# A change to a kernel

A Trainium2 kernel in Tile for eight cores. Each change is traced through the code before it is run; then its result is given, and at the end why.

## The inputs

From the reference program:

~~~python
kernel_name = 'mk_decoder_preln_d1_seqx_r2_d578eb'
~~~

The reference program's inputs, by name, type and shape, before any split over the cores:

~~~text
x: bfloat16 [8, 512, 512]
ctx_1024: bfloat16 [8, 512, 512]
L0_attn_W_attn: bfloat16 [512, 1536]
L0_attn_b_attn: bfloat16 [1536]
L0_attn_W_proj: bfloat16 [512, 512]
L0_attn_b_proj: bfloat16 [512]
L0_attn_q_gamma: bfloat16 [32]
L0_attn_q_beta: bfloat16 [32]
L0_attn_k_gamma: bfloat16 [32]
L0_attn_k_beta: bfloat16 [32]
L0_xattn_Wq: bfloat16 [512, 512]
L0_xattn_bq: bfloat16 [512]
L0_xattn_Wk: bfloat16 [512, 512]
L0_xattn_bk: bfloat16 [512]
L0_xattn_Wv: bfloat16 [512, 512]
L0_xattn_bv: bfloat16 [512]
L0_xattn_Wo: bfloat16 [512, 512]
L0_xattn_bo: bfloat16 [512]
L0_ffn_w_gate: bfloat16 [2048, 512]
L0_ffn_w_up: bfloat16 [2048, 512]
L0_ffn_w_down: bfloat16 [512, 2048]
~~~

## The kernel

This version passes the check below. Lines that stand in the diff are not repeated here, as marked.

~~~python
import contextlib
import concourse.bass as bass
import concourse.tile as tile
from concourse import mybir
DT = mybir.dt
F32, BF16, FP16 = DT.float32, DT.bfloat16, DT.float16
ALU = mybir.AluOpType
AF = mybir.ActivationFunctionType
AX = mybir.AxisListType
MESH = ("core_a", "core_b", "hbm")
P, T, D, H, HD, INNER = 128, 512, 512, 16, 32, 2048
NT = T // P
NC = D // P
UH = 4
NU = NT * H // UH
UT = H // UH
NCH = 8
EPS = 1e-5
NEG = -1e30
CAUSAL = -1e9
SCALE = HD ** -0.5
GROUPS = [list(range(8))]
def input_shard_spec():
    return {
        "x": (MESH, None, None),
        "ctx_1024": (MESH, None, None),
        "L0_ffn_w_gate": (MESH, None),
        "L0_ffn_w_up": (MESH, None),
        "L0_ffn_w_down": (None, MESH),
    }
def kernel(tc, ins, outs):
    nc = tc.nc
    out = outs[0]
    V, S, G, PE = nc.vector, nc.scalar, nc.gpsimd, nc.tensor
    with contextlib.ExitStack() as es:
        cp = es.enter_context(tc.sbuf_pool(name="const", bufs=1))
        wp = es.enter_context(tc.sbuf_pool(name="work", bufs=2))
        sp = es.enter_context(tc.sbuf_pool(name="small", bufs=4))
        ps_o = es.enter_context(tc.psum_pool(name="ps_o", bufs=1))
        pro_stack = contextlib.ExitStack()
        pro = pro_stack.enter_context(tc.sbuf_pool(name="pro", bufs=1))
        ps_pro = pro_stack.enter_context(tc.psum_pool(name="ps_pro", bufs=7))
        mode = ["pro"]
        banks = {}
        turn = [0]
        def pm(shape, dtype=F32):
            if mode[0] == "pro":
                return ps_pro.tile(shape, dtype, name="p")
            if mode[0] == "main":
                return banks["m"].tile(shape, dtype, name="m")
            turn[0] += 1
            nm = "ambem"[turn[0] % 5]
            return banks[nm].tile(shape, dtype, name=nm)
# ... lines 54 to 63 stand in the diff
            nc.scalar.dma_start(out=wattn[:, c], in_=war[:, c])
        nc.sync.dma_start(out=x_sb[:, 2:4], in_=xr[:, 2:4])
        rvec = {}
        for n, w in (("L0_attn_b_attn", 3 * D), ("L0_attn_q_gamma", HD), ("L0_attn_q_beta", HD), ("L0_attn_k_gamma", HD),
                     ("L0_attn_k_beta", HD), ("L0_xattn_bk", D), ("L0_xattn_bv", D), ("L0_xattn_bq", D),
                     ("L0_attn_b_proj", D), ("L0_xattn_bo", D)):
            rvec[n] = cp.tile([1, w], BF16, name="row" + n)
        small = list(rvec)
        def load_rows(names):
            for n in names:
                nc.sync.dma_start(out=rvec[n][:], in_=ins[n][:].unsqueeze(0))
        load_rows(small[0:5])
        ctxT = pro.tile([P, NC, T], BF16, name="ctxT")
        nc.sync.dma_start_transpose(out=ctxT[:], in_=ins["ctx_1024"][0])
        wT = {}
        for n in ("Wk", "Wv", "Wq", "Wo"):
            wT[n] = (pro if n in ("Wk", "Wv") else cp).tile([P, NC, D], BF16, name="wT" + n)
        for n in ("Wk", "Wv"):
            nc.sync.dma_start_transpose(out=wT[n][:], in_=ins["L0_xattn_" + n][:, :])
        load_rows(small[5:])
        wproj = cp.tile([P, NC, D], BF16, name="wproj")
        nc.sync.dma_start(out=wproj[:], in_=ins["L0_attn_W_proj"][:, :].rearrange("(c p) o -> p c o", p=P))
        nc.sync.dma_start_transpose(out=wT["Wq"][:], in_=ins["L0_xattn_Wq"][:, :])
        wl = pro.tile([P, 3, 1024], BF16, name="wl")
        nc.sync.dma_start_transpose(out=wl[:, 0].rearrange("p (c o) -> p c o", c=NC), in_=ins["L0_ffn_w_gate"][:, :])
        nc.sync.dma_start_transpose(out=wl[:, 1].rearrange("p (c o) -> p c o", c=NC), in_=ins["L0_ffn_w_up"][:, :])
        nc.sync.dma_start_transpose(out=wl[:, 2].rearrange("p (c o) -> p c o", c=2), in_=ins["L0_ffn_w_down"][:, :])
        nc.sync.dma_start_transpose(out=wT["Wo"][:], in_=ins["L0_xattn_Wo"][:, :])
        def const(shape, dtype, name, value):
            t = cp.tile(shape, dtype, name=name)
            V.memset(t[:], value)
            return t
        neghalf = const([P, 1], F32, "neghalf", -0.5)
        eps_col = const([P, 1], F32, "eps_col", EPS)
        magic = const([P, 1], F32, "magic", -1536.0)
        ident = const([P, P], BF16, "ident", 0.0)
        G.affine_select(out=ident[:], in_=ident[:], compare_op=ALU.not_equal, fill=1.0, base=0, pattern=[[-1, P]], channel_multiplier=1)
        cmask = const([P, P], BF16, "cmask", 0.0)
        G.affine_select(out=cmask[:], in_=cmask[:], compare_op=ALU.is_ge, fill=CAUSAL, base=0, pattern=[[-1, P]], channel_multiplier=1)
        hmask = const([P, 4], F32, "hmask", 1.0)
        G.affine_select(out=hmask[:], in_=hmask[:], compare_op=ALU.is_ge, fill=0.0, base=0, pattern=[[-HD, 4]], channel_multiplier=1)
        G.affine_select(out=hmask[:], in_=hmask[:], compare_op=ALU.is_ge, fill=0.0, base=HD - 1, pattern=[[HD, 4]], channel_multiplier=-1)
        ones_row = const([1, P], BF16, "ones_row", 1.0)
        ones_bf = const([P, P], BF16, "ones_bf", 1.0)
        ones_f = const([P, P], F32, "ones_f", 1.0)
        blk = const([P, P], BF16, "blk", 1.0 / HD)
        V.tensor_tensor(blk[:].rearrange("p (a b) -> p a b", a=4), blk[:].rearrange("p (a b) -> p a b", a=4),
                        hmask[:].unsqueeze(2).to_broadcast([P, 4, HD]), ALU.mult)
        cen = cp.tile([P, P], BF16, name="cen")
        V.tensor_tensor(cen[:], ident[:], blk[:], ALU.subtract)
        ident16 = cp.tile([P, P], FP16, name="ident16")
        V.tensor_copy(ident16[:], ident[:])
# ... lines 116 to 131 stand in the diff
                for c in range(4):
                    PE.transpose(pt[:, c], src[:, (a + c) * P:(a + c + 1) * P], ident[:])
                S.copy(dst[:, a:a + 4], pt[:])
        def transpose_q(dst, src, n):
            for a in range(0, n, 4):
                pt = pm([P, 4, P], FP16)
                for c in range(4):
# ... lines 139 to 181 stand in the diff
            if b < 4:
# ... lines 183 to 227 stand in the diff
            PE.matmul(pt[:, 0:3], ones_f[:], tot[:, 0:3], start=True, stop=True)
# ... lines 229 to 238 stand in the diff
                cc.wait_inc(cc.sems[0], 16, acquire=[wall[:]])
        x1s, xqs, x2s, osb, selfo = {}, {}, {}, {}, {}
        outr = out.rearrange("r (t p) d -> t p r d", p=P)
        obank = ps_o.tile([P, 3, UH, HD + 1], F32, name="obank")
        def normalize(o, o_ps):
            rec = sp.tile([P, UH, 1], F32, name="rec")
            V.reciprocal(rec[:], o_ps[:, :, HD:HD + 1])
            V.tensor_tensor(o, o_ps[:, :, 0:HD], rec[:].to_broadcast([P, UH, HD]), ALU.mult)
        ov = {}
        def out_transpose(key, o):
            ov[key] = wp.tile([P, NC, P], BF16, name="oT")
            transpose_tile(ov[key][:], o[:].rearrange("p h d -> p (h d)"), NC)
        def out_project(key, w, brow):
            pp = pm([P, D])
            for c in range(NC):
# ... lines 254 to 271 stand in the diff
            if h == 0:
                selfo[i] = wp.tile([P, H, HD], BF16, name="o"), sp.tile([P, H], F32, name="mx")
            s = pm([P, T])
            PE.matmul(s[:, 0:nk * P], qT[:, h // 4, i * P:nk * P], kpad[:, h, 0:nk * P], start=True, stop=False)
            PE.matmul(s[:, i * P:nk * P], ident[:], cmask[:], start=False, stop=True)
            sv[i, h] = s
        def self_max(i, h):
            nk = i + 1
            s, mx = sv[i, h], selfo[i][1]
            V.tensor_reduce(mx[:, h:h + 1], s[:, 0:nk * P], AX.X, ALU.max)
            dg = wp.tile([P, P], BF16, name="dg", bufs=4)
            G.tensor_scalar(dg[:], ident[:], mx[:, h:h + 1], -1.0, ALU.mult, ALU.mult)
            sv[i, h] = dg
        def self_exp(i, h):
            nk = i + 1
            dg = sv[i, h]
            st = pd()
            for j in range(nk):
                PE.matmul(st[:, j], kpad[:, h, j * P:(j + 1) * P], qT[:, h // 4, i * P:nk * P], start=True, stop=False)
                PE.matmul(st[:, j], ones_bf[:], dg[:], start=False, stop=j != i)
                if j == i:
                    PE.matmul(st[:, j], cmask[:], ident[:], start=False, stop=True)
            pT = wp.tile([P, 4, P], BF16, name="pTs", bufs=3)
            S.activation(pT[:, 0:nk], st[:, 0:nk], AF.Exp)
            sv[i, h] = pT
# ... lines 297 to 306 stand in the diff
            x1s[i] = x1
# ... lines 308 to 314 stand in the diff
            transpose_tile(h2T[:], sv[i][:], NC)
            sv[i] = h2T
        def self_q(i):
            xq = wp.tile([P, 4, P], BF16, name="xq", bufs=3)
            pq = pm([P, 4, P])
            for b in range(4):
                for c in range(NC):
                    PE.matmul(pq[:, b], wT["Wq"][:, c, b * P:(b + 1) * P], sv[i][:, c], start=c == 0, stop=c == NC - 1)
            for b in range(4):
                S.activation(xq[:, b], pq[:, b], AF.Identity, bias=colf[:, 16 + b:17 + b], scale=SCALE)
            xqs[i] = xq
        def self_steps(i):
            return [lambda: out_transpose(("s", i), selfo[i][0]), lambda: out_project(("s", i), wproj, rvec["L0_attn_b_proj"]),
                    lambda: self_ln(i), lambda: self_ln2(i), lambda: self_ln3(i), lambda: self_q(i)]
        N = NT * H
# ... lines 330 to 336 stand in the diff
            ch, rounds = [], []
            if n < N:
                cd = cv["cd", n] = fp.tile([P, NCH * 8], F32, name="cands", bufs=3)
                s = cv.pop(("a", n))
                for c in range(NCH):
                    ch.append(lambda c=c: V.max(cd[:, c * 8:(c + 1) * 8], s[:, c * (T // NCH):(c + 1) * (T // NCH)]))
            u, k = (n - 1) // UH, (n - 1) % UH
            if n > 0:
                if k == 0:
                    tops[u] = fp.tile([P, UH, 3, 8], F32, name="tops", bufs=2)
                pd = cv.pop(("cd", n - 1))
                for r in range(3):
                    rounds.append(lambda r=r: V.max(tops[u][:, k, r], pd[:]))
                    if r < 2:
                        rounds.append(lambda r=r: V.match_replace(pd[:], tops[u][:, k, r], pd[:], NEG))
            for j in range(NCH):
                if j < len(rounds):
                    rounds[j]()
                if j < len(ch):
                    ch[j]()
            if n > 0 and k == UH - 1:
# ... lines 358 to 364 stand in the diff
            cv["pen", n] = pen
        def below_mask(n):
            PE.matmul(cv["b", n][:], ident[:], cv.pop(("pen", n))[:], start=False, stop=True, skip_group_check=True)
        def below_max(n):
            u, k = n // UH, n % UH
            if k == 0:
                y8s[u] = fp.tile([P, UH, 8], F32, name="y8", bufs=2)
            V.max(y8s[u][:, k], cv.pop(("b", n))[:])
            if k == UH - 1:
                oh = wp.tile([P, UH, 8], F32, name="oh")
                V.tensor_tensor(oh[:], cnts[:, u * UH:(u + 1) * UH].unsqueeze(2).to_broadcast([P, UH, 8]), tgt[:], ALU.is_equal)
                V.tensor_tensor(oh[:], oh[:], y8s[u][:], ALU.mult)
                thr[u] = sp.tile([P, UH], F32, name="thr")
# ... lines 378 to 384 stand in the diff
            cv["pen2", n] = pen
        def attend_exp(n):
            h = n % H
            pen = cv.pop(("pen2", n))
            st = pd()
            for j in range(4):
                PE.matmul(st[:, j], xkpad[:, h, j * P:(j + 1) * P], xqs[n // H][:, h // 4], start=True, stop=False)
                PE.matmul(st[:, j], pen[:, j * P:(j + 1) * P], ident[:], start=False, stop=True)
            pT = fp.tile([P, 4, P], BF16, name="pT", bufs=3)
            S.activation(pT[:], st[:], AF.Exp)
            cv["pT", n] = pT
        def attend_pv(n):
            pT = cv.pop(("pT", n))
            for j in range(4):
                PE.matmul(obank[:, 1 + n // UH % 2, n % UH], pT[:, j], xvaug[:, j, n % H], start=j == 0, stop=j == 3)
        def attend_norm(n):
            i, h = n // H, n % H
            if h == 0:
                osb[i] = wp.tile([P, H, HD], BF16, name="ox")
            if n % UH == UH - 1:
                normalize(osb[i][:, h - UH + 1:h + 1], obank[:, 1 + n // UH % 2])
        fst = {}
        def ffn_ln(i):
            x2 = fp.tile([P, D], F32, name="x2", bufs=2)
            V.tensor_tensor(x2[:], ov["x", i][:], x1s[i][:], ALU.add)
# ... lines 410 to 416 stand in the diff
            am = sp.tile([P, 4], F32, name="am")
            V.tensor_reduce(am[:, 0:1], h3[:], AX.X, ALU.max, apply_absolute_value=True)
# ... lines 419 to 427 stand in the diff
            qbT = fp.tile([P, NC, P], BF16, name="qbT")
            transpose_q(qbT[:], fst[i][2][:], NC)
            fst[i][2] = qbT
            fst[i].append(fp.tile([P, INNER], F32, name="gu"))
            fst[i].append(sp.tile([P, 4], F32, name="gmax"))
        def ffn_gate(i, k):
            am, qbT = fst[i][1:3]
# ... lines 435 to 442 stand in the diff
            G.tensor_scalar(th[:], th[:], 1.0, 1.0, ALU.mult, ALU.add)
            G.tensor_tensor(sg[:], th[:], gs[:], ALU.mult)
            fst[i, k] = sg
        def ffn_up(i, k):
            qbT = fst[i][2]
            pu = pm([P, 512])
            for c in range(NC):
                PE.matmul(pu[:], qbT[:, c], wall[:, 2 * k:2 * k + 2, 1, c * 256:(c + 1) * 256], start=c == 0, stop=c == NC - 1)
            fst[i, k] = fst[i, k], pu
        def ffn_glu(i, k):
            sg, pu = fst[i, k]
            am, gu = fst[i][1], fst[i][3]
            V.scalar_tensor_tensor(gu[:, k * 512:(k + 1) * 512], pu[:], am[:, 3:4], sg[:], ALU.mult, ALU.mult)
        def ffn_max(i, k):
            V.tensor_reduce(fst[i][4][:, k:k + 1], fst[i][3][:, k * 512:(k + 1) * 512], AX.X, ALU.max, apply_absolute_value=True)
        def ffn_quant2(i):
            gu, gmax = fst[i][3], fst[i][4]
            am2 = sp.tile([P, 3], F32, name="am2")
            V.tensor_reduce(am2[:, 0:1], gmax[:], AX.X, ALU.max)
            V.tensor_scalar(am2[:, 0:1], am2[:, 0:1], 1e-5, 1.0 / 127, ALU.max, ALU.mult)
# ... lines 463 to 469 stand in the diff
        def ffn_transpose2(i, a):
            transpose_q(fst[i][3][:, a:a + 8], fst[i][2][:, a * P:(a + 8) * P], 8)
        def ffn_down(i, a):
            if a == 0:
                fst[i][4] = pm([P, D])
            pd, gqT = fst[i][4], fst[i][3]
            for c in range(a, a + 4):
                PE.matmul(pd[:], gqT[:, c], wall[:, c // 2, 2, (c % 2) * 512:(c % 2) * 512 + 512], start=c == 0, stop=c == 15)
        def ffn_res(i):
            x3 = wp.tile([P, D], BF16, name="x3")
            V.scalar_tensor_tensor(x3[:], fst[i][4][:], fst[i][1][:, 2:3], fst[i][0][:], ALU.mult, ALU.add)
            fst[i] = x3
        def ffn_gather(i):
            gath = fp.tile([P, 8, D], BF16, name="gath")
            with tc.collective(replica_groups=GROUPS, shared_outs=[gath[:]], sems=1) as cc:
                cc.remote_dma_broadcast_einops(gath[:], fst[i][:], remote_sem=cc.sems[0], repeat="R p f -> S p R f")
                cc.wait_inc(cc.sems[0], 16, acquire=[gath[:]])
            nc.sync.dma_start(out=outr[i], in_=gath[:])
        def ffn_steps(i):
            r = [(0, 50, lambda: out_transpose(("x", i), osb[i])), (1, 50, lambda: out_project(("x", i), wT["Wo"], rvec["L0_xattn_bo"])),
                 (2, 19, lambda: ffn_ln(i)), (3, 19, lambda: ffn_ln2(i)), (4, 19, lambda: ffn_quant(i)), (5, 50, lambda: ffn_transpose(i))]
            for k in range(4):
                r.append((6 + 2 * k, 20, lambda k=k: ffn_gate(i, k)))
                r.append((7 + 2 * k, 20, lambda k=k: ffn_up(i, k)))
                r.append((8 + 2 * k, 19, lambda k=k: ffn_glu(i, k)))
                r.append((8 + 2 * k, 26, lambda k=k: ffn_max(i, k)))
            r += [(15, 35, lambda: ffn_quant2(i)), (16, 50, lambda: ffn_transpose2(i, 0)), (17, 50, lambda: ffn_transpose2(i, 8))]
# ... lines 497 to 512 stand in the diff
        for nm, n in (("a", 1), ("b", 2), ("e", 1), ("d", 1), ("m", 2)):
            banks[nm] = es.enter_context(tc.psum_pool(name="ps_" + nm, bufs=n, reuse_waits="tile"))
        LB, LA = 5, 10
        ev = [[] for _ in range(N + 60)]
        def at(slot, order, f):
            ev[slot].append((order, len(ev[slot]), f))
        scores("a", 0)
        for n in range(N + 1):
            at(n, 16, lambda n=n: cand(n))
        for n in range(N):
            if n + 1 < N:
                at(n, 31, lambda n=n: scores("a", n + 1))
            sb = n + LB if n < N - UH else N + 1 + (n - N + UH) // 2
            at(sb, 5.5, lambda n=n: scores("b", n))
            at(sb, 5.5, lambda n=n: below_sign(n))
            at(sb + 1, 4, lambda n=n: below_mask(n))
            at(sb + 1, 18, lambda n=n: below_max(n))
            sa = n + LA
            if n >= N - 2 * UH:
                sa = N + 3 + (n - N + 2 * UH) // 2
            at(sa, 5, lambda n=n: scores("e", n))
            at(sa, 5, lambda n=n: attend_mask(n))
            at(sa + 1, 6, lambda n=n: attend_exp(n))
            at(sa + 2, 7, lambda n=n: attend_pv(n))
            at(sa + 2, 48, lambda n=n: attend_norm(n))
# ... lines 538 to 544 stand in the diff
            at(t + 1, 34, lambda i=i, h=h: self_exp(i, h))
            at(t + 2, 7.5, lambda i=i, h=h: self_pv(i, h))
            at(t + 2, 7.5 if i == 1 else 48, lambda i=i, h=h: self_norm(i, h))
            if h == H - 1:
                for j, f in enumerate(self_steps(i)):
                    at(t + 2 + j, 19 if j in (2, 3) else 50, f)
# ... lines 551 to 561 stand in the diff
~~~

## The check

Each version is built for the chip and then run in the instruction-level simulator with its race detector on. The run must end, and the outputs must be finite and agree with the reference within bounds. A version can fail by a data race, a semaphore race, a deadlock, NaN or inf, wrong values, a read of memory that it has not written, or a refusal by the build. The simulator fills memory that was never written with NaN and refuses most reads of bytes that still belong to an earlier tile. Tile gives a tile its slot at its first write; tiles of one tag take their slots in the order in which the code first writes them, while other ready work may be reordered; a deadlock over slots is found when the kernel is built.

## Change 1, to the kernel above

~~~diff
--- before.py
+++ after.py
@@ -54,10 +54,14 @@
         def pd():
             if mode[0] == "pro":
                 return ps_pro.tile([P, 4, P], F32, name="p")
-            return banks["d"].tile([P, 4, P], F32, name="d")
+            if mode[0] == "tail":
+                turn[0] += 1
+            nm = "d" if mode[0] == "main" else "db"[turn[0] % 2]
+            return banks[nm].tile([P, 4, P], F32, name=nm)
         x_sb = cp.tile([P, NT, D], BF16, name="x_sb")
         xr = ins["x"][0].rearrange("(t p) d -> p t d", p=P)
-        nc.sync.dma_start(out=x_sb[:, 0:2], in_=xr[:, 0:2])
+        nc.sync.dma_start(out=x_sb[:, 0], in_=xr[:, 0])
+        nc.sync.dma_start(out=x_sb[:, 1], in_=xr[:, 1])
         wattn = pro.tile([P, NC, 3 * D], BF16, name="wattn")
         war = ins["L0_attn_W_attn"][:, :].rearrange("(c p) o -> p c o", p=P)
         for c in range(NC):
@@ -116,16 +120,6 @@
         tgt = cp.tile([P, UH, 8], F32, name="tgt")
         for j in range(8):
             V.memset(tgt[:, :, j:j + 1], float(2 * (31 - j) - T - 1))
-        def ln_stats(src):
-            st = sp.tile([P, 6], F32, name="st")
-            V.bn_stats(st[:], src)
-            mv = sp.tile([P, 2], F32, name="mv")
-            V.bn_aggr(mv[:], st[:])
-            rs = sp.tile([P, 2], F32, name="rs")
-            V.tensor_scalar(rs[:, 0:1], mv[:, 1:2], EPS, None, ALU.add)
-            G.tensor_tensor(rs[:, 0:1], rs[:, 0:1], neghalf[:], ALU.pow)
-            V.tensor_scalar(rs[:, 1:2], mv[:, 0:1], rs[:, 0:1], -1.0, ALU.mult, ALU.mult)
-            return rs
         def transpose_tile(dst, src, n):
             for a in range(0, n, 4):
                 pt = pm([P, 4, P], BF16)
@@ -139,43 +133,68 @@
                     PE.transpose(pt[:, c], src[:, (a + c) * P:(a + c + 1) * P], ident16[:])
                 S.activation(dst[:, a:a + 4], pt[:], AF.Identity, bias=magic[:])
         hT = pro.tile([P, NC, T], BF16, name="hT")
-        for t in range(NT):
-            rs = ln_stats(x_sb[:, t])
+        ln1 = {}
+        def ln_mean_var(src):
+            st = sp.tile([P, 6], F32, name="st")
+            V.bn_stats(st[:], src)
+            mv = sp.tile([P, 2], F32, name="mv")
+            V.bn_aggr(mv[:], st[:])
+            rs = sp.tile([P, 2], F32, name="rs")
+            V.tensor_scalar(rs[:, 0:1], mv[:, 1:2], EPS, None, ALU.add)
+            G.tensor_tensor(rs[:, 0:1], rs[:, 0:1], neghalf[:], ALU.pow)
+            return mv, rs
+        def ln_apply(eng, dst, src, mv, rs):
+            V.tensor_scalar(rs[:, 1:2], mv[:, 0:1], rs[:, 0:1], -1.0, ALU.mult, ALU.mult)
+            eng.tensor_scalar(dst, src, rs[:, 0:1], rs[:, 1:2], ALU.mult, ALU.add)
+        def ln1_stats(t):
+            ln1[t] = ln_mean_var(x_sb[:, t])
+        def ln1_out(t):
             h = wp.tile([P, D], BF16, name="h")
-            V.tensor_scalar(h[:], x_sb[:, t], rs[:, 0:1], rs[:, 1:2], ALU.mult, ALU.add)
+            ln_apply(V, h[:], x_sb[:, t], *ln1[t])
             transpose_tile(hT[:, :, t * P:(t + 1) * P], h[:], NC)
-        pc0 = pm([P, 20])
-        def column(j, row):
-            PE.matmul(pc0[:, j:j + 1], row, ones_row[0:1, 0:1], start=True, stop=True)
-        for j in range(8):
-            column(j, rvec["L0_attn_b_attn"][:, j * P:(j + 1) * P])
-        for j, n in enumerate(("q_gamma", "q_beta", "k_gamma", "k_beta")):
-            rep = cp.tile([1, 4, HD], BF16, name="rep" + n)
-            V.tensor_copy(rep[:], rvec["L0_attn_" + n][:].unsqueeze(1).to_broadcast([1, 4, HD]))
-            column(8 + j, rep[:].rearrange("p a b -> p (a b)"))
-        for j in range(4):
-            column(12 + j, rvec["L0_xattn_bk"][:, j * P:(j + 1) * P])
-            column(16 + j, rvec["L0_xattn_bq"][:, j * P:(j + 1) * P])
         colf = cp.tile([P, 20], F32, name="colf")
-        V.tensor_copy(colf[:], pc0[:])
-        V.tensor_scalar(colf[:, 8:10], colf[:, 8:10], SCALE, None, ALU.mult)
-        V.tensor_scalar(colf[:, 16:20], colf[:, 16:20], SCALE, None, ALU.mult)
+        def columns(lo, hi):
+            pc0 = pm([P, 20])
+            for j in range(lo, hi):
+                if j < 8:
+                    row = rvec["L0_attn_b_attn"][:, j * P:(j + 1) * P]
+                elif j < 12:
+                    n = ("q_gamma", "q_beta", "k_gamma", "k_beta")[j - 8]
+                    rep = cp.tile([1, 4, HD], BF16, name="rep" + n)
+                    V.tensor_copy(rep[:], rvec["L0_attn_" + n][:].unsqueeze(1).to_broadcast([1, 4, HD]))
+                    row = rep[:].rearrange("p a b -> p (a b)")
+                else:
+                    row = rvec["L0_xattn_bk" if j < 16 else "L0_xattn_bq"][:, (j % 4) * P:(j % 4 + 1) * P]
+                PE.matmul(pc0[:, j:j + 1], row, ones_row[0:1, 0:1], start=True, stop=True)
+            V.tensor_copy(colf[:, lo:hi], pc0[:, lo:hi])
+            for a, b in ((8, 10), (16, 20)):
+                if lo <= a < hi:
+                    V.tensor_scalar(colf[:, a:b], colf[:, a:b], SCALE, None, ALU.mult)
         qT = cp.tile([P, 4, T], BF16, name="qT")
         kpad = cp.tile([P, H, T], BF16, name="kpad")
-        for b in (0, 4, 1, 5, 2, 6, 3, 7):
+        qk = {}
+        def qk_mm(b):
             pq = pm([P, T])
             for c in range(NC):
                 PE.matmul(pq[:], wattn[:, c, b * P:(b + 1) * P], hT[:, c], start=c == 0, stop=c == NC - 1)
             raw = pro.tile([P, T], BF16, name="qraw", bufs=2)
             V.tensor_scalar(raw[:], pq[:], colf[:, b:b + 1], None, ALU.add)
+            qk[b] = raw
+        def qk_cen(b):
             pc = pm([P, T])
-            PE.matmul(pc[:], cen[:], raw[:], start=True, stop=True)
+            PE.matmul(pc[:], cen[:], qk[b][:], start=True, stop=True)
             sq = pro.tile([P, T], BF16, name="sq", bufs=2)
             S.activation(sq[:], pc[:], AF.Square)
+            qk[b] = pc, sq
+        def qk_var(b):
+            pc, sq = qk[b]
             pv = pm([P, T])
             PE.matmul(pv[:], blk[:], sq[:], start=True, stop=True)
             rstd = pro.tile([P, T], F32, name="rstd", bufs=2)
             S.activation(rstd[:], pv[:], AF.Abs_reciprocal_sqrt, bias=eps_col[:])
+            qk[b] = pc, rstd
+        def qk_out(b):
+            pc, rstd = qk.pop(b)
             j = 8 if b < 4 else 10
             qn = pro.tile([P, T], BF16, name="qn", bufs=2)
             V.scalar_tensor_tensor(qn[:], pc[:], colf[:, j:j + 1], rstd[:], ALU.mult, ALU.mult)
@@ -183,45 +202,46 @@
                 V.tensor_scalar(qT[:, b], qn[:], colf[:, j + 1:j + 2], None, ALU.add)
             else:
                 for r in range(4):
-                    G.tensor_scalar(kpad[:, (b - 4) * 4 + r], qn[:], colf[:, j + 1:j + 2], hmask[:, r:r + 1], ALU.add, ALU.mult)
+                    (V, G, G, V)[r].tensor_scalar(kpad[:, (b - 4) * 4 + r], qn[:], colf[:, j + 1:j + 2], hmask[:, r:r + 1], ALU.add, ALU.mult)
         vaug = cp.tile([P, NT, H, HD + 1], BF16, name="vaug")
         G.memset(vaug[:, :, :, HD:HD + 1], 1.0)
-        for t in range(NT):
+        xvaug = cp.tile([P, NT, H, HD + 1], BF16, name="xvaug")
+        G.memset(xvaug[:, :, :, HD:HD + 1], 1.0)
+        xkpad = cp.tile([P, H, T], BF16, name="xkpad")
+        def values(dst, t, src, w, brow):
             pv = pm([P, D])
             for c in range(NC):
-                PE.matmul(pv[:], hT[:, c, t * P:(t + 1) * P], wattn[:, c, 2 * D:], start=c == 0, stop=False)
-            PE.matmul(pv[:], ones_row[:], rvec["L0_attn_b_attn"][:, 2 * D:], start=False, stop=True)
-            S.copy(vaug[:, t, :, 0:HD], pv[:].rearrange("p (h d) -> p h d", h=H))
-        xkpad = cp.tile([P, H, T], BF16, name="xkpad")
-        xvaug = cp.tile([P, NT, H, HD + 1], BF16, name="xvaug")
-        def context_kv():
-            for b in range(4):
-                pk = pm([P, T])
-                for c in range(NC):
-                    PE.matmul(pk[:], wT["Wk"][:, c, b * P:(b + 1) * P], ctxT[:, c], start=c == 0, stop=c == NC - 1)
-                kt = pro.tile([P, T], BF16, name="qn", bufs=2)
-                S.activation(kt[:], pk[:], AF.Identity, bias=colf[:, 12 + b:13 + b])
-                for r in range(4):
-                    V.tensor_scalar(xkpad[:, b * 4 + r], kt[:], hmask[:, r:r + 1], None, ALU.mult)
-            G.memset(xvaug[:, :, :, HD:HD + 1], 1.0)
-            for t in range(NT):
-                pv = pm([P, D])
-                for c in range(NC):
-                    PE.matmul(pv[:], ctxT[:, c, t * P:(t + 1) * P], wT["Wv"][:, c], start=c == 0, stop=False)
-                PE.matmul(pv[:], ones_row[:], rvec["L0_xattn_bv"][:], start=False, stop=True)
-                S.copy(xvaug[:, t, :, 0:HD], pv[:].rearrange("p (h d) -> p h d", h=H))
+                PE.matmul(pv[:], src[:, c, t * P:(t + 1) * P], w[:, c], start=c == 0, stop=False)
+            PE.matmul(pv[:], ones_row[:], brow, start=False, stop=True)
+            S.copy(dst[:, t, :, 0:HD], pv[:].rearrange("p (h d) -> p h d", h=H))
+        def v_self(t):
+            values(vaug, t, hT, wattn[:, :, 2 * D:], rvec["L0_attn_b_attn"][:, 2 * D:])
+        def v_ctx(t):
+            values(xvaug, t, ctxT, wT["Wv"], rvec["L0_xattn_bv"][:])
+        def k_ctx(b):
+            pk = pm([P, T])
+            for c in range(NC):
+                PE.matmul(pk[:], wT["Wk"][:, c, b * P:(b + 1) * P], ctxT[:, c], start=c == 0, stop=c == NC - 1)
+            kt = pro.tile([P, T], BF16, name="kt")
+            S.activation(kt[:], pk[:], AF.Identity, bias=colf[:, 12 + b:13 + b])
+            qk["c", b] = kt
+        def k_ctx_pad(b):
+            kt = qk.pop(("c", b))
+            for r in range(4):
+                V.tensor_scalar(xkpad[:, b * 4 + r], kt[:], hmask[:, r:r + 1], None, ALU.mult)
         wscale = cp.tile([P, 9], F32, name="wscale")
         wall = cp.tile([P, 8, 3, 1024], BF16, name="wall")
-        def ffn_weights():
-            parts = cp.tile([P, 4], F32, name="wparts")
-            V.memset(parts[:], 0.0)
-            for wi in range(3):
-                junk = pro.tile([P, 1024], BF16, name="junk")
-                S.activation(junk[:], wl[:, wi], AF.Abs, accum_out=parts[:, wi:wi + 1])
-            allp = cp.tile([P, 8, 4], F32, name="allp")
+        parts = cp.tile([P, 4], F32, name="wparts")
+        allp = cp.tile([P, 8, 4], F32, name="allp")
+        V.memset(parts[:], 0.0)
+        def w_abs(wi):
+            junk = pro.tile([P, 1024], BF16, name="junk")
+            S.activation(junk[:], wl[:, wi], AF.Abs, accum_out=parts[:, wi:wi + 1])
+        def w_share():
             with tc.collective(replica_groups=GROUPS, shared_outs=[allp[:]], sems=1) as cc:
                 cc.remote_dma_broadcast_einops(allp[:], parts[:], remote_sem=cc.sems[0], repeat="R p f -> S p R f")
                 cc.wait_inc(cc.sems[0], 16, acquire=[allp[:]])
+        def w_scale():
             tot = cp.tile([P, 4], F32, name="wtot")
             V.tensor_reduce(tot[:], allp[:].rearrange("p r f -> p f r"), AX.X, ALU.add)
             pt = pm([P, 4])
@@ -229,10 +249,11 @@
             V.tensor_scalar(wscale[:, 0:3], pt[:, 0:3], 1.0 / (D * INNER), 1e-5, ALU.mult, ALU.max)
             V.tensor_scalar(wscale[:, 3:6], wscale[:, 0:3], 0.5, None, ALU.mult)
             V.tensor_scalar(wscale[:, 6:9], wscale[:, 0:3], -0.5, None, ALU.mult)
-            for wi in range(3):
-                neg = pro.tile([P, 1024], BF16, name="junk")
-                V.tensor_scalar(neg[:], wl[:, wi], wscale[:, 6 + wi:7 + wi], None, ALU.is_lt)
-                V.scalar_tensor_tensor(wl[:, wi], wl[:, wi], wscale[:, 3 + wi:4 + wi], neg[:], ALU.is_gt, ALU.subtract)
+        def w_ternary(wi):
+            neg = pro.tile([P, 1024], BF16, name="junk")
+            V.tensor_scalar(neg[:], wl[:, wi], wscale[:, 6 + wi:7 + wi], None, ALU.is_lt)
+            V.scalar_tensor_tensor(wl[:, wi], wl[:, wi], wscale[:, 3 + wi:4 + wi], neg[:], ALU.is_gt, ALU.subtract)
+        def w_send():
             with tc.collective(replica_groups=GROUPS, shared_outs=[wall[:]], sems=1) as cc:
                 cc.remote_dma_broadcast_einops(wall[:].rearrange("p r a b -> p r (a b)"), wl[:].rearrange("p a b -> p (a b)"),
                                                remote_sem=cc.sems[0], repeat="R p f -> S p R f")
@@ -254,18 +275,6 @@
                 PE.matmul(pp[:], ov[key][:, c], w[:, c], start=c == 0, stop=False)
             PE.matmul(pp[:], ones_row[:], brow[:], start=False, stop=True)
             ov[key] = pp
-        def ln_mean_var(src):
-            st = sp.tile([P, 6], F32, name="st")
-            V.bn_stats(st[:], src)
-            mv = sp.tile([P, 2], F32, name="mv")
-            V.bn_aggr(mv[:], st[:])
-            rs = sp.tile([P, 2], F32, name="rs")
-            V.tensor_scalar(rs[:, 0:1], mv[:, 1:2], EPS, None, ALU.add)
-            G.tensor_tensor(rs[:, 0:1], rs[:, 0:1], neghalf[:], ALU.pow)
-            return mv, rs
-        def ln_apply(dst, src, mv, rs):
-            V.tensor_scalar(rs[:, 1:2], mv[:, 0:1], rs[:, 0:1], -1.0, ALU.mult, ALU.mult)
-            G.tensor_scalar(dst, src, rs[:, 0:1], rs[:, 1:2], ALU.mult, ALU.add)
         sv = {}
         def self_smm(i, h):
             nk = i + 1
@@ -297,10 +306,10 @@
         def self_pv(i, h):
             pT = sv.pop((i, h))
             for j in range(i + 1):
-                PE.matmul(obank[:, 0, h % UH], pT[:, j], vaug[:, j, h], start=j == 0, stop=j == i)
+                PE.matmul(obank[:, int(i == 1), h % UH], pT[:, j], vaug[:, j, h], start=j == 0, stop=j == i)
         def self_norm(i, h):
             if h % UH == UH - 1:
-                normalize(selfo[i][0][:, h - UH + 1:h + 1], obank[:, 0])
+                normalize(selfo[i][0][:, h - UH + 1:h + 1], obank[:, int(i == 1)])
         def self_ln(i):
             x1 = wp.tile([P, D], F32, name="x1", bufs=4)
             V.tensor_tensor(x1[:], ov["s", i][:], x_sb[:, i], ALU.add)
@@ -308,7 +317,7 @@
             sv[i] = ln_mean_var(x1[:])
         def self_ln2(i):
             h2 = wp.tile([P, D], BF16, name="h")
-            ln_apply(h2[:], x1s[i][:], *sv[i])
+            ln_apply(G, h2[:], x1s[i][:], *sv[i])
             sv[i] = h2
         def self_ln3(i):
             h2T = wp.tile([P, NC, P], BF16, name="h2T")
@@ -330,7 +339,8 @@
         negs, y8s, thr, cands, tops, cv = {}, {}, {}, {}, {}, {}
         cnts = cp.tile([P, NT * H], F32, name="cnts")
         def scores(nm, n):
-            s = banks[nm].tile([P, T], F32, name=nm)
+            bank = nm if mode[0] == "main" else "ea"[n % 2]
+            s = banks[bank].tile([P, T], F32, name=bank)
             PE.matmul(s[:], xqs[n // H][:, n % H // 4], xkpad[:, n % H], start=True, stop=True, skip_group_check=True)
             cv[nm, n] = s
         def cand(n):
@@ -358,7 +368,7 @@
                 negs[u] = fp.tile([P, UH, 3, 8], F32, name="negs", bufs=5)
                 V.tensor_scalar(negs[u][:], tops[u][:], -1.0, None, ALU.mult)
         def below_sign(n):
-            sg = fp.tile([P, T], BF16, name="sgn", bufs=3)
+            sg = fp.tile([P, T], BF16, name="sgn", bufs=2)
             S.activation(sg[:], cv["b", n][:], AF.Sign, bias=negs[n // UH][:, n % UH, 2, 7:8], accum_out=cnts[:, n:n + 1])
             pen = fp.tile([P, T], BF16, name="pen", bufs=3)
             G.tensor_scalar(pen[:], sg[:], 1.0, NEG, ALU.add, ALU.mult)
@@ -378,7 +388,7 @@
                 V.tensor_reduce(thr[u][:], oh[:], AX.X, ALU.add)
         def attend_mask(n):
             u, k = n // UH, n % UH
-            lack = fp.tile([P, T], BF16, name="lack", bufs=3)
+            lack = fp.tile([P, T], BF16, name="lack", bufs=2)
             S.activation(lack[:], cv.pop(("e", n))[:], AF.Relu, bias=thr[u][:, k:k + 1], scale=-1.0)
             pen = fp.tile([P, T], BF16, name="pen2", bufs=3)
             G.tensor_scalar(pen[:], lack[:], NEG, negs[u][:, k, 0, 0:1], ALU.mult, ALU.add)
@@ -410,7 +420,7 @@
             fst[i] = [x2, ln_mean_var(x2[:])]
         def ffn_ln2(i):
             h3 = fp.tile([P, D], F32, name="h3")
-            ln_apply(h3[:], fst[i][0][:], *fst[i][1])
+            ln_apply(V if i == NT - 1 else G, h3[:], fst[i][0][:], *fst[i][1])
             fst[i][1] = h3
         def ffn_quant(i):
             h3 = fst[i][1]
@@ -419,9 +429,12 @@
             V.tensor_scalar(am[:, 0:1], am[:, 0:1], 1e-5, 1.0 / 127, ALU.max, ALU.mult)
             V.reciprocal(am[:, 1:2], am[:, 0:1])
             V.tensor_scalar(am[:, 2:3], wscale[:, 0:1], am[:, 0:1], 0.5, ALU.mult, ALU.mult)
-            V.tensor_tensor(am[:, 3:4], wscale[:, 1:2], am[:, 0:1], ALU.mult)
+            if i == NT - 1:
+                V.tensor_scalar(am[:, 3:4], wscale[:, 1:2], am[:, 0:1], am[:, 2:3], ALU.mult, ALU.mult)
+            else:
+                V.tensor_tensor(am[:, 3:4], wscale[:, 1:2], am[:, 0:1], ALU.mult)
             q16 = fp.tile([P, D], FP16, name="q16")
-            G.tensor_scalar(q16[:], h3[:], am[:, 1:2], 1536.0, ALU.mult, ALU.add)
+            (V if i == NT - 1 else G).tensor_scalar(q16[:], h3[:], am[:, 1:2], 1536.0, ALU.mult, ALU.add)
             fst[i][1] = am
             fst[i].append(q16)
         def ffn_transpose(i):
@@ -435,8 +448,13 @@
             pg = pm([P, 512])
             for c in range(NC):
                 PE.matmul(pg[:], qbT[:, c], wall[:, 2 * k:2 * k + 2, 0, c * 256:(c + 1) * 256], start=c == 0, stop=c == NC - 1)
-            th = fp.tile([P, 512], F32, name="th")
+            th = fp.tile([P, 512], F32, name="th", bufs=2)
             S.activation(th[:], pg[:], AF.Tanh, scale=am[:, 2:3])
+            if i == NT - 1:
+                sg = fp.tile([P, 512], F32, name="sg", bufs=2)
+                V.scalar_tensor_tensor(sg[:], th[:], 1.0, pg[:], ALU.add, ALU.mult)
+                fst[i, k] = sg
+                return
             gs = fp.tile([P, 512], F32, name="gs")
             S.activation(gs[:], pg[:], AF.Copy, scale=am[:, 2:3])
             sg = fp.tile([P, 512], F32, name="sg", bufs=2)
@@ -463,7 +481,8 @@
             V.reciprocal(am2[:, 1:2], am2[:, 0:1])
             V.tensor_tensor(am2[:, 2:3], wscale[:, 2:3], am2[:, 0:1], ALU.mult)
             g16 = fp.tile([P, INNER], FP16, name="g16")
-            V.tensor_scalar(g16[:], gu[:], am2[:, 1:2], 1536.0, ALU.mult, ALU.add)
+            for k in range(4):
+                V.tensor_scalar(g16[:, k * 512:(k + 1) * 512], gu[:, k * 512:(k + 1) * 512], am2[:, 1:2], 1536.0, ALU.mult, ALU.add)
             fst[i][1] = am2
             fst[i][2] = g16
             fst[i][3] = fp.tile([P, 16, P], BF16, name="gqT")
@@ -497,16 +516,56 @@
             r += [(18 + a // 4, 20, lambda a=a: ffn_down(i, a)) for a in range(0, 16, 4)]
             r += [(22, 19, lambda: ffn_res(i)), (23, 60, lambda: ffn_gather(i))]
             return r
-        context_kv()
-        ffn_weights()
+        pev = [[] for _ in range(40)]
+        B = (0, 4, 1, 5, 2, 6, 3, 7)
+        def pat(slot, order, f):
+            pev[slot].append((order, len(pev[slot]), f))
+        for t, b in enumerate(B):
+            pat(t, 4, lambda b=b: qk_mm(b))
+            pat(t + 1, 3, lambda b=b: qk_cen(b))
+            pat(t + 1, 6, lambda b=b: qk_var(b))
+            pat(t + 2, 2, lambda b=b: qk_out(b))
+        pat(2, 8, lambda: v_self(0))
+        pat(3, 8, lambda: columns(12, 20))
+        for b in range(4):
+            pat(4 + b, 8, lambda b=b: k_ctx(b))
+            pat(5 + b, 9, lambda b=b: k_ctx_pad(b))
+        for t in range(1, 4):
+            pat(7 + t, 8, lambda t=t: v_self(t))
+        for t in range(4):
+            pat(11 + t, 8, lambda t=t: v_ctx(t))
+        for wi in range(3):
+            pat(10 + 2 * wi, 9, lambda wi=wi: w_abs(wi))
+            pat(20 + wi, 9, lambda wi=wi: w_ternary(wi))
+        pat(15, 9, w_share)
+        pat(19, 9, w_scale)
+        pat(24, 9, w_send)
         for h in range(H):
-            self_smm(0, h)
-            self_max(0, h)
-            self_exp(0, h)
-            self_pv(0, h)
-            self_norm(0, h)
-        for f in self_steps(0):
-            f()
+            for i, t in ((0, 10 + h // 2), (1, 17 + h // 2)):
+                pat(t, 4, lambda i=i, h=h: self_smm(i, h))
+                pat(t, 5, lambda i=i, h=h: self_max(i, h))
+                pat(t + 1, 3, lambda i=i, h=h: self_exp(i, h))
+                pat(t + 2, 2, lambda i=i, h=h: self_pv(i, h))
+                pat(t + 2, 2, lambda i=i, h=h: self_norm(i, h))
+        for j, f in enumerate(self_steps(0)):
+            pat(19 + j, 1, f)
+        ms = es.enter_context(contextlib.ExitStack())
+        ms.enter_context(tc.manual_schedule(engines={mybir.EngineType.PE, mybir.EngineType.Activation, mybir.EngineType.DVE, mybir.EngineType.Pool}))
+        warm = pm([P, P])
+        for _ in range(60):
+            PE.matmul(warm[:], ones_bf[:], ones_bf[:], start=True, stop=True)
+        ln1_stats(0)
+        ln1_stats(1)
+        ln1_out(0)
+        ln1_stats(2)
+        ln1_out(1)
+        ln1_stats(3)
+        ln1_out(2)
+        ln1_out(3)
+        columns(0, 12)
+        for slot in pev:
+            for _, _, f in sorted(slot, key=lambda e: e[:2]):
+                f()
         mode[0] = "main"
         pro_stack.close()
         fp = es.enter_context(tc.sbuf_pool(name="ffn", bufs=1, reuse_waits="tile"))
@@ -538,7 +597,9 @@
             last = sa + 3
         start = {}
         for h in range(H):
-            start[1, h], start[2, h], start[3, h] = h // 2, 8 + h, 24 + h
+            start[2, h], start[3, h] = 2 + h, 20 + h
+        for j, f in enumerate(self_steps(1)):
+            at(j, 19 if j in (2, 3) else 50, f)
         for (i, h), t in start.items():
             at(t, 8, lambda i=i, h=h: self_smm(i, h))
             at(t, 36, lambda i=i, h=h: self_max(i, h))
@@ -551,11 +612,11 @@
         for i in range(NT):
             for t, order, f in ffn_steps(i):
                 at(min(H * i + H - 1 + LA + 3, last) + t, order, f)
-        with tc.manual_schedule(engines={mybir.EngineType.PE, mybir.EngineType.Activation, mybir.EngineType.DVE, mybir.EngineType.Pool}):
-            for slot in range(last):
-                for order, _, f in sorted(ev[slot], key=lambda e: e[:2]):
-                    f()
+        for slot in range(N + 3):
+            for _, _, f in sorted(ev[slot], key=lambda e: e[:2]):
+                f()
+        ms.close()
         mode[0] = "tail"
-        for slot in range(last, len(ev)):
-            for order, _, f in sorted(ev[slot], key=lambda e: e[:2]):
+        for slot in range(N + 3, len(ev)):
+            for _, _, f in sorted(ev[slot], key=lambda e: e[:2]):
                 f()
~~~

### Trace

1. Hunks in order.
- `pd()`: in tail mode it takes bank `d` or `b` by the parity of `turn`, which `pm()` raises too. The x load is split in two.
- `ln_stats` is removed; `ln_mean_var` and `ln_apply(eng, ...)` move up. `ln1_stats`/`ln1_out` use `st`, `mv`, `rs`, `h`.
- `columns(lo, hi)` fills `colf` in two parts.
- The q/k loop is cut into `qk_mm`, `qk_cen`, `qk_var`, `qk_out`; `kpad` is split over V and G.
- `values`, `k_ctx`, `k_ctx_pad` with a new tag `kt` (one slot); `w_*` pieces.
- `self_pv`/`self_norm` use `obank` row 1 for i == 1.
- `scores` uses banks `e`/`a` in the tail; `sgn` and `lack` drop to 2 slots, `th` rises to 2.
- The last token tile's FFN gets V variants; `g16` is written in four pieces.
- A new prologue table `pev`, and manual scheduling over prologue and main.
- The main loop ends at N + 3; self attention for i == 1 moves to the prologue.

2. `colf` columns. `columns(0, 12)` runs before the table and writes 0..11, scaling 8:10. `columns(12, 20)` stands at slot 3, order 8, and scales 16:20. The first reader of column 12 is `k_ctx(0)` at slot 4. Each call copies only `pc0[:, lo:hi]`, the columns its matmuls wrote. Closed.

3. q/k stages. `qk_mm(B[t])` is at slot t, `qk_cen` at t+1 order 3, `qk_var` at t+1 order 6, `qk_out` at t+2 order 2. First trip: b = 0 at slots 0, 1, 1, 2. Last: b = 7 at slots 7, 8, 8, 9. Across a slot boundary one `pc` stays live, well within the seven `p` slots. `qraw`, `sq` and `rstd` have two slots and at most two live tiles. `qT` and `kpad` are complete after slot 9, and the first `self_smm` is at slot 10.

4. Does one `kt` slot lock up? `k_ctx(1)` at slot 5 order 8 precedes `k_ctx_pad(0)` at slot 5 order 9. The second `kt` write on ScalarE waits for four VectorE reads of the first. Those reads need only the first `kt`, already written, and `hmask`. No VectorE instruction stands between them that needs the second `kt`. ScalarE merely waits; there is no cycle.

5. Slot 17 and 18, where both token tiles overlap. `self_smm` for (1,0), (1,1), (0,14), (0,15) allocates four `p` tiles before the maxima, under seven. Four `dg` tiles fit four slots, since slot 16's were read at slot 17 order 3. At slot 18 order 3 four `pTs` tiles meet three slots: the fourth exponential, (0,15), waits for `self_pv(1, 0)` at slot 19 order 2. TensorE in between has the two score products of slot 18 and the transposes of slot 19. These need VectorE results and a `p` slot, of which only the fourth `st` is pinned. ScalarE's copy of the transposes comes after the fourth exponential but does not stand in front of `self_pv(1, 0)` on TensorE. No cycle appears.

6. Those slot 19 transposes raise a question: is their source complete? `for j, f in enumerate(self_steps(0)): pat(19 + j, 1, f)` puts `out_transpose(("s", 0), selfo[0][0])` at slot 19, order 1. The attention of i = 0 starts at `10 + h // 2`.
- h = 0: start 10, `self_norm` call at 12.
- h = 3: start 11, norm at 13, writes heads 0..3.
- h = 11: start 15, norm at 17, writes heads 8..11.
- h = 15: start 17, `pat(t + 2, 2, lambda i=i, h=h: self_norm(i, h))` is slot 19, order 2, writes heads 12..15.

The loop calls `sorted(slot, key=lambda e: e[:2])`, so order 1 comes before order 2.

7. Can anything still order that write before the read? Dependencies come from the traced order. At the trace of `transpose_tile(ov[key][:], o[:].rearrange("p h d -> p (h d)"), NC)` only heads 0..11 have a writer. Column block c = 3 is columns 384..511, exactly heads 12..15. The later `normalize(selfo[i][0][:, 12:16], ...)` becomes a write after a read, and waits for the transposes. So on every schedule the fourth transpose reads 128 unwritten columns.

8. What do those bytes hold? The tile is `wp.tile([P, H, HD], BF16, name="o")`, tag `o`, two slots in a pool opened before `pro`. `selfo[0]` is the first tile of that tag; `selfo[1]` takes the other slot. No earlier tile wrote the slot and nothing presets it, so the bytes were never written and hold the simulator's NaN. The values would go through `S.copy` into `oT`, through `out_project`, into `x1` and every row of token tile 0.

9. The same check for i = 1: h = 15 starts at 24, norm at 26, and `self_steps(1)` runs in the main table, afterwards. For i = 2 and 3 the steps are at `t + 2 + j`, order 50, after norm at order 7.5 or 48. Only i = 0 is misplaced.

10. Last-tile FFN arithmetic. Formerly sg = (th + 1)·pg·am2 and gu = pu·am3·sg. Now sg = (th + 1)·pg, and am3 carries am2. The product agrees. `V.scalar_tensor_tensor(sg[:], th[:], 1.0, pg[:], ...)` has one PSUM tensor input, within the limit the Trainium skill's PSUM page gives for VectorE.

11. `obank` row 1 for i == 1 stays in the same bank. Each group is issued whole before the next start, so clearing the bits, as that PSUM page describes, breaks no open sum. The row's main-loop users come later.

12. Weights: `w_abs` at 10, 12, 14; `w_share` at 15; `w_scale` at 19; `w_ternary` at 20..22; `w_send` at 24. Each reader follows its writer. The warm tile is never read. SBUF growth is `kt` at 1 KiB in the prologue and `th` at 2 KiB against 2 KiB saved; small.

13. Weighing. No build refusal or cycle was found. The transpose of heads 12..15 before their only write is certain, and is met in the prologue. The forecast is a read of never-written memory; its symptom would be NaN, so a NaN report is the near alternative.

Verdict before the run: it reads memory that it has not written, or goes out of bounds (chance of passing: 4 in 100).

### Result

The version produced NaN or inf.

~~~text
concourse.bass_interp.WorkerFailure: Worker process crashed during simulation: 1 (exit code 1), 2 (exit code 1), 3 (exit code 1), 4 (exit code 1), 5 (exit code 1), 6 (exit code 1), 7 (exit code 1), 8 (exit code 1)
Worker 1 raised bass_rust.NonfiniteError: p_903 has 16384 nan elements, 25%
(The other workers' errors are in this exception's `raised`, and on stderr.)
~~~

## Trying a fix

Steps 6 to 8 found this: the 16384 NaN elements in p_903 are 128 by 128, the fourth transpose, heads 12..15, and 25% of the [P, 4, P] tile. The repair must trace out_transpose after self_norm(0, 15); one slot later delays the whole chain.

~~~diff
--- before.py
+++ after.py
@@ -549,5 +549,5 @@
                 pat(t + 2, 2, lambda i=i, h=h: self_norm(i, h))
         for j, f in enumerate(self_steps(0)):
-            pat(19 + j, 1, f)
+            pat(20 + j, 1, f)
         ms = es.enter_context(contextlib.ExitStack())
         ms.enter_context(tc.manual_schedule(engines={mybir.EngineType.PE, mybir.EngineType.Activation, mybir.EngineType.DVE, mybir.EngineType.Pool}))
~~~

The six steps now stand at slots 20 to 25, after the norm at slot 19, order 2, so all four blocks have writers before the read. xqs[0] is still ready before scores("a", 0), and slot 25 lies within pev's 40. TensorE gets less work before self_pv(1, 0), so the pTs wait is no harder. No space is added. The tail, with its new bank rotation, was not reached by the failed run and may hide another fault. Chance of passing: 84 in 100.

The patched version passed the check.

The pass confirms that moving the chain behind `self_norm(0, 15)` removes the NaN, and that the prologue and the tail raise no further failure in the simulator; the patched version was not run on a chip. The patch cures the fault: the transposes now wait for heads 12..15. It gives up one slot of the table for all six steps, where a later order within slot 19 would have kept their slots.

## Why change 1 failed

A read waits only for writes traced before it; a write traced later becomes a write after a read. That is how Tile builds its dependencies, from each tile's access history. Before the change, `self_steps(0)` ran after the whole loop over `h`, so every `self_norm(0, h)` was traced first.

On a chip this is harm too: by the printed order the transpose takes whatever bytes the slot held for heads 12..15 of token tile 0, and these flow into `out_project` and `x1`. Not run.

The trace in hindsight. The real cause was reached: step 6 decided it, by setting slot 19 order 1 against order 2, and step 7's block c = 3 matches the share that the message gives. Step 13 expected a reported read of unwritten memory and named NaN as the near alternative; the message shows the NaN.

Step 9 is false in "norm at order 7.5 or 48": `start` holds only i = 2 and 3, so `7.5 if i == 1 else 48` gives 48. Its "order 50" for all the steps is false as well: `19 if j in (2, 3) else 50` puts `self_ln` and `self_ln2` at order 19. Its conclusion stands, since `out_transpose` is at order 50.

The patched version settles the doubts closed in steps 4, 10 and 11 as far as the simulator goes. Step 5 argued over transposes that stand before `self_pv(1, 0)`; the patched version has them after it, so there the evidence is that the failing version was built, since a deadlock over slots is found at the build. No step named a second fault, and the run showed none.

To carry over. When straight-line code is moved into a slot table sorted by (slot, order), compare the key of each consumer with that of the last producer of its buffer, taking the final loop index, here head 15.
